# A change to a kernel

A Trainium2 kernel in raw Bass. Each change is traced through the code before it is run; then its result is given, and at the end why.

## The inputs

The reference program's inputs, by name, type and shape:

~~~text
x: float32 [2, 1024, 256]
cond_1024: float32 [2, 256]
L0_cond_weight: float32 [256, 256]
L0_ffn_w_gate: float32 [704, 256]
L0_ffn_w_up: float32 [704, 256]
L0_ffn_w_down: float32 [256, 704]
L1_cond_Wk: float32 [256, 768]
L1_cond_Wr: float32 [256, 768]
L1_ffn_router_w: float32 [32, 256]
L1_ffn_router_b: float32 [32]
L1_ffn_weights1: float32 [32, 256, 64]
L1_ffn_bias1: float32 [32, 64]
L1_ffn_weights2: float32 [32, 64, 256]
L1_ffn_bias2: float32 [32, 256]
~~~

## The kernel

This version passes the check below. Parts that the changes do not touch are left out, as marked.

~~~python
from contextlib import ExitStack
import concourse.bass as bass
from concourse import mybir
ALU = mybir.AluOpType
ACT = mybir.ActivationFunctionType
AX = mybir.AxisListType
F32 = mybir.dt.float32
F16 = mybir.dt.float16
BF16 = mybir.dt.bfloat16
I32 = mybir.dt.int32
P = 128
QB = 16
EXPONENT = 0x7F800000
ROUND = 1.5 * 2.0 ** 22
W_SCALE = 32.0
H_SCALE = 16.0
GATE_SCALE = W_SCALE * H_SCALE
FAR = 1e30
HIGH, LOW = 0, 1
PARTS = ((HIGH, HIGH), (HIGH, LOW), (LOW, HIGH))
NODE = 5
TRIO = 3
def build(nc, x, xt, condt, w_mod, w_gu, w_down, wk, wr, router, router_b, w1, b1, w2, b2, out):
    CH, _, KD, _ = xt.shape
    B = condt.shape[2]
    D = KD * P
    STEPS = P // B
    GU = w_gu.shape[1]
    FF = GU * 64
    KF = (FF + P - 1) // P
    FR = FF - (KF - 1) * P
    G3 = wk.shape[2]
    E = router.shape[2]
    HID = w1.shape[2]
    NB = HID // P
    GRP = 4
    NQ = NB // GRP
    PIECE = 3 * D
    W = KD * B
    REP = 13
    LANE = 2 * B
    BLOCK = 64
    RING = 512 // BLOCK
    SEED = 4
    with ExitStack() as ctx:
        def sb(name, shape, dt=F32):
            return ctx.enter_context(nc.sbuf_tensor(name, shape, dt))
        def bank(name):
            return ctx.enter_context(nc.psum_tensor(name, [P, 512], F32))
        def sem(name):
            return ctx.enter_context(nc.semaphore(name))
        gates = ctx.enter_context(nc.psum_tensor("gates", [P, 3, 512], F32))
        turn_a, turn_b = bank("turn_a"), bank("turn_b")
        mm_a, mm_b, mm_c = bank("mm_a"), bank("mm_b"), bank("mm_c")
        wq_s = sb("wq_s", [P, GU * D + KD * FF])
        wgu_t = sb("wgu_t", [P, KD, GU * P])
        wdown_t = sb("wdown_t", [P, KF, D])
        wmod_s = sb("wmod_s", [P, KD, D])
        wmod2 = sb("wmod2", [P, KD, D])
        wk_s = sb("wk_s", [P, KD, G3])
        wr_s = sb("wr_s", [P, KD, G3])
        wr_h = sb("wr_h", [P, 2, KD, G3], F16)
# ... lines 63 to 73 left out
        zeros = sb("zeros", [P, 512], F16)
# ... lines 75 to 82 left out
        x_s = sb("x_s", [P, D])
# ... lines 84 to 93 left out
        hq_t = sb("hq_t", [P, KF, P])
# ... lines 95 to 100 left out
        x1 = sb("x1", [P, 3, D])
        x1_t = sb("x1_t", [P, KD, P])
        xp_gf = sb("xp_gf", [P, KD, STEPS, 3 * B])
        xp_o = sb("xp_o", [P, STEPS, W])
        pace = sb("pace", [P, KD, B, TRIO])
        state = sb("state", [P, 2, 2, KD, B, TRIO], F16)
        fold = sb("fold", [P, W, NODE, 2])
        cells = sb("cells", [P, W, NODE])
# ... lines 109 to 123 left out
        consts, cleared, zeroed, ys_ready = sem("consts"), sem("cleared"), sem("zeroed"), sem("ys_ready")
# ... lines 125 to 131 left out
        gu_done, sig_ready, hh_ready = sem("gu_done"), sem("sig_ready"), sem("hh_ready")
        hq_ready, hq_turned, hq_kept = sem("hq_ready"), sem("hq_turned"), sem("hq_kept")
        down_done, x1_ready, x1_turned, x1_kept = sem("down_done"), sem("x1_ready"), sem("x1_turned"), sem("x1_kept")
        xp_done, xp_ready = sem("xp_done"), sem("xp_ready")
        gf_seeded, o_seeded = sem("gf_seeded"), sem("o_seeded")
        gf_done, o_done = sem("gf_done"), sem("o_done")
        gf_ready, o_ready, tc_ready = sem("gf_ready"), sem("o_ready"), sem("tc_ready")
        c_ready, u_kept, hi_ready, lo_ready = sem("c_ready"), sem("u_kept"), sem("hi_ready"), sem("lo_ready")
        logits_done, top_ready = sem("logits_done"), sem("top_ready")
        oh_turned, oht_ready = sem("oh_turned"), sem("oht_ready")
        hist_kept = sem("hist_kept")
        hid_done, hid_ready, hid_cast, hid_split = sem("hid_done"), sem("hid_ready"), sem("hid_cast"), sem("hid_split")
        y_cut = sem("y_cut")
# ... lines 145 to 150 left out
            pieces.append((w_down[:, k], GU * D + k * FF, FF, None, k))
        NW = len(pieces)
        GUW = NW - KD
        in_wq = [sem(f"in_wq_{i}") for i in range(NW)]
        block = ctx.enter_context(nc.Block())
        gu_tiles = [(n, min(4, GU - n)) for n in range(0, GU, 4)]
        gu_banks = (mm_a, mm_b, mm_c)
        hid_banks = (mm_a, mm_b, mm_a, mm_b)
        splits = [(w1_s[:, i * D:(i + 1) * D], w1_h[:, HIGH].rearrange("p k h -> p (k h)")[:, i * D:(i + 1) * D],
                   w1_h[:, LOW].rearrange("p k h -> p (k h)")[:, i * D:(i + 1) * D]) for i in range(KD * HID // D)]
        splits += [(w2_s[:, i * D:(i + 1) * D], w2_h[:, HIGH, i], w2_h[:, LOW, i]) for i in range(NB)]
        splits.insert(2, (router_s[:], router_h[:, HIGH].rearrange("p k e -> p (k e)"),
                          router_h[:, LOW].rearrange("p k e -> p (k e)")))
        split_places = (*range(0, 3), *range(11, 18), *range(40, 48), *range(49, 64))
        hidden_places = {28: (0, 0), 29: (0, 1), 32: (1, 0), 34: (1, 1), 37: (2, 0), 38: (2, 1), 42: (3, 0), 43: (3, 1)}
        hid_cast_places = {30: (0, 0), 31: (0, 1), 35: (1, 0), 36: (1, 1), 39: (2, 0), 40: (2, 1), 44: (3, 0), 45: (3, 1)}
        hid_split_places = {40: (0, 0), 41: (0, 1), 42: (1, 0), 43: (1, 1), 44: (2, 0), 46: (2, 1), 47: (3, 0), 49: (3, 1)}
        tail_banks = (mm_a, mm_b, mm_c, turn_a)
        xp_banks = (mm_a, mm_b, mm_c)
        h_parts = ((0, 2 * P, range(0, 2)), (2 * P, FF, range(2, KF)))
        def rows_of(f):
            return P if f < KF - 1 else FR
        def turn_banks(i):
            return (turn_a, turn_b) if i >= GUW else ((turn_a, mm_a), (mm_b, mm_c))[i % 2]
        @block.sync
        def _(sp):
            def load_wq(i):
                raw, at, w, _, _ = pieces[i]
                sp.dma_start(wq_s[:, at:at + w], raw).then_inc(in_wq[i], 16)
            sp.dma_start(cond_s[:], condt).then_inc(in_cond, 16)
            sp.dma_start(wmod_s[:], w_mod).then_inc(in_mod, 16)
            sp.dma_start(xt_s[:], xt[0]).then_inc(in_xt, 16)
            for i in range(GUW):
                load_wq(i)
            sp.dma_start(wr_s[:], wr).then_inc(in_wr, 16)
            for i in range(GUW, NW):
                load_wq(i)
            sp.dma_start(x_s[:], x[0]).then_inc(in_x, 16)
            sp.dma_start(wk_s[:], wk).then_inc(in_wk, 16)
            sp.dma_start(router_s[:], router.rearrange("p k e -> p (k e)")).then_inc(in_small, 16)
            sp.dma_start(rb_s[:], router_b).then_inc(in_small, 16)
            sp.dma_start(b1_s[:], b1).then_inc(in_small, 16)
            sp.dma_start(b2_s[:], b2).then_inc(in_small, 16)
            sp.dma_start(w1_s[:], w1.rearrange("p k h -> p (k h)")).then_inc(in_w1, 16)
            sp.dma_start(w2_s[:], w2.rearrange("p n d -> p (n d)")).then_inc(in_w2, 16)
            for n in range(1, CH):
                sp.wait_ge(xm_ready, n)
                sp.dma_start(xt_s[:], xt[n]).then_inc(in_xt, 16)
                sp.wait_ge(x1_ready, n)
                sp.dma_start(x_s[:], x[n]).then_inc(in_x, 16)
                if n >= 4:
                    sp.wait_ge(y_ready, n - 3)
                    sp.dma_start(out[n - 4], y_s[:]).then_inc(y_free, 16)
            for m in range(CH - 4, CH):
                sp.wait_ge(y_ready, m + 1)
                sp.dma_start(out[m], y_s[:]).then_inc(y_free, 16)
            sp.wait_ge(in_w1, 16)
            sp.wait_ge(in_w2, 16)
            sp.wait_ge(in_x, 16 * CH)
            sp.wait_ge(in_xt, 16 * CH)
            sp.wait_ge(y_free, 16 * CH)
        @block.gpsimd
        def _(pool):
            pool.memset(ones[:], 1.0).then_inc(consts, 1)
            pool.memset(spread[:], 1.0).then_inc(consts, 1)
            pool.iota(iota_m[:], pattern=[[1, E]], base=-E, channel_multiplier=0,
                      allow_small_or_imprecise_dtypes=True).then_inc(consts, 1)
            pool.wait_ge(consts, 3)
            pool.affine_select(out=ident[:], in_=ones[:], pattern=[[1, P]], compare_op=ALU.is_equal,
                               fill=0.0, base=0, channel_multiplier=-1).then_inc(consts, 1)
            pool.affine_select(out=spread[:E], in_=spread[:E], pattern=[[1, HID]], compare_op=ALU.is_ge,
                               fill=0.0, base=0, channel_multiplier=-(HID // E)).then_inc(consts, 1)
            pool.wait_ge(consts, 5)
            pool.affine_select(out=spread[:E], in_=spread[:E], pattern=[[-1, HID]], compare_op=ALU.is_ge,
                               fill=0.0, base=HID // E - 1, channel_multiplier=HID // E).then_inc(consts, 1)
            pool.wait_ge(consts, 6)
            pool.tensor_scalar(spread[:], spread[:], -1.0, FAR, ALU.add, ALU.mult).then_inc(consts, 1)
            pool.wait_ge(wr_high, 1)
            pool.tensor_tensor(wr_h[:, LOW], wr_s[:], wr_h[:, HIGH], ALU.subtract).then_inc(wr_split, 1)
        @block.tensor
        def _(pe):
            def modulated(n, k):
                if k == 0:
                    pe.wait_ge(xm_ready, n + 1)
                mm = pe.matmul(mm_a[:, :D], xm[:, k], wmod_s[:, k], start=(k == 0), stop=(k == KD - 1))
                if k == KD - 1:
                    mm.then_inc(mod_done, 1)
            def turn_weights(i):
                _, _, w, _, _ = pieces[i]
                src = (hq, hq_odd)[i % 2]
                pe.wait_ge(wq_ready, i + 1)
                if i >= 2:
                    pe.wait_ge(wq_kept, i if i > GUW else i - 1)
                for j in range((w + P - 1) // P):
                    rows = min(P, w - j * P)
                    tb = turn_banks(i)[j // 4]
                    mm = pe.transpose(tb[:rows, (j % 4) * P:(j % 4 + 1) * P], src[:, j * P:j * P + rows], ident[:])
                mm.then_inc(wq_turned, 1)
            def turn_oq(n):
                pe.wait_ge(oq_ready, n + 1)
                for k in range(KD):
                    mm = pe.transpose(turn_a[:, k * P:(k + 1) * P], oq[:, k * P:(k + 1) * P], ident[:])
                mm.then_inc(oq_turned, 1)
            def gate_up(n, i, part):
                (n0, w), bk = gu_tiles[i], gu_banks[i]
                if i == 0 and part == 0:
                    pe.wait_ge(oq_kept, n + 1)
                if w == 4:
                    a0, a1, ks, parts = part // 2 * D, part // 2 * D + D, (part % 2,), 4
                else:
                    a0, a1, ks, parts = part * P, (part + 1) * P, range(KD), 3
                for k in ks:
                    mm = pe.matmul(bk[:, a0:a1], oq_t[:, k], wgu_t[:, k, n0 * P + a0:n0 * P + a1],
                                   start=(k == 0), stop=(k == KD - 1))
                if part == parts - 1:
                    mm.then_inc(gu_done, 1)
            def turn_hq(n, part):
                pe.wait_ge(hq_ready, 2 * n + part + 1)
                if part == 1:
                    pe.wait_ge(hq_kept, 2 * n + 1)
                tiles = h_parts[part][2]
                for f in tiles:
                    rows, at = rows_of(f), (f - tiles[0]) * P
                    mm = pe.transpose(turn_a[:rows, at:at + P], hq[:, f * P:f * P + rows], ident[:])
                mm.then_inc(hq_turned, 1)
            def down(n, f):
                if f == 0:
                    pe.wait_ge(hq_kept, 2 * n + 2)
                rows = rows_of(f)
                mm = pe.matmul(mm_c[:, :D], hq_t[:rows, f], wdown_t[:rows, f], start=(f == 0), stop=(f == KF - 1))
                if f == KF - 1:
                    mm.then_inc(down_done, 1)
            def turn_x1(n):
                pe.wait_ge(x1_ready, n + 1)
                for k in range(KD):
                    mm = pe.transpose(turn_a[:, k * P:(k + 1) * P], x1[:, n % 3, k * P:(k + 1) * P], ident[:])
                mm.then_inc(x1_turned, 1)
            def x_product(n, g, m):
                if g == 0 and m == 0:
                    pe.wait_ge(x1_kept, n + 1)
                for k in range(KD):
                    mm = pe.matmul(xp_banks[g][:, m * P:(m + 1) * P], wk_s[:, k, g * D + m * P:g * D + (m + 1) * P],
                                   x1_t[:, k], start=(k == 0), stop=(k == KD - 1))
                if m == KD - 1:
                    mm.then_inc(xp_done, 1)
            def recurrent(c, s):
                col = s % RING * BLOCK
                st = c * STEPS + s
                def product(bk, lane, g, w, part, m, k):
                    sums = gates[:, bk, col:col + BLOCK].rearrange("p (r q) -> p r q", q=LANE)
                    return pe.matmul(sums[:, :REP, lane * B:(lane + 1) * B],
                                     wr_h[:, w, k, g * D + m * P:g * D + (m + 1) * P],
                                     state[:, s % 2, part, k, :, 1].unsqueeze(1).to_broadcast([P, REP, B]),
                                     start=False, stop=True, skip_group_check=True)
                def gf(w, part, m, k):
                    product(m, 0, 2, w, part, m, k)
                    return product(m, 1, 0, w, part, m, k)
                pe.wait_ge(hi_ready, KD * st + 1)
                if s % SEED == 0:
                    pe.wait_ge(gf_seeded, c * (STEPS // SEED) + s // SEED + 1)
                for m in range(KD):
                    gf(HIGH, HIGH, m, 0)
                    gf(LOW, HIGH, m, 0)
                pe.wait_ge(hi_ready, KD * st + 2)
                gf(HIGH, HIGH, 0, 1)
                gf(LOW, HIGH, 0, 1)
                for k in range(KD):
                    pe.wait_ge(lo_ready, KD * st + k + 1)
                    mm = gf(HIGH, LOW, 0, k)
                mm.then_inc(gf_done, 1)
                gf(HIGH, HIGH, 1, 1)
                gf(LOW, HIGH, 1, 1)
                for k in range(KD):
                    mm = gf(HIGH, LOW, 1, k)
                mm.then_inc(gf_done, 1)
                if st == 0:
                    pe.wait_ge(o_seeded, 1)
                elif s % SEED == 1 and s + SEED - 1 < STEPS:
                    pe.wait_ge(o_seeded, c * (STEPS // SEED) + s // SEED + 2)
                elif s == STEPS - 1 and c + 1 < CH:
                    pe.wait_ge(o_seeded, (c + 1) * (STEPS // SEED) + 1)
                for a, w in PARTS:
                    for m in range(KD):
                        for k in range(KD):
                            mm = product(2, m, 1, w, a, m, k)
                mm.then_inc(o_done, 1)
            def route(m):
                pe.wait_ge(hist_kept, (m + 1) * STEPS)
                for a, w in PARTS:
                    for k in range(KD):
                        mm = pe.matmul(turn_a[:, :E], hist[:, m % 2, a, k], router_h[:, w, k],
                                       start=(a + w + k == 0), stop=(a == LOW and k == KD - 1))
                mm.then_inc(logits_done, 1)
            def turn_onehot(m):
                pe.wait_ge(top_ready, m + 1)
                pe.transpose(turn_a[:E, :P], onehot[:], ident[:]).then_inc(oh_turned, 1)
            def out_bias(m):
                pe.wait_ge(oht_ready, m + 1)
                pe.matmul(turn_b[:, :D], oh_t[:], b2_s[:], start=True, stop=False, skip_group_check=True)
            def first(m, q, j, bk=None):
                b0 = (q * GRP + j) * P
                dst = (bk or hid_banks[q])[:, j * P:(j + 1) * P]
                if j == 0:
                    pe.wait_ge(oht_ready, m + 1)
                pe.matmul(dst, spread[:, b0:b0 + P], oh_tb[:], start=True, stop=False)
                for a, w in PARTS:
                    for k in range(KD):
                        mm = pe.matmul(dst, w1_h[:, w, k, b0:b0 + P], hist[:, m % 2, a, k], start=False,
                                       stop=(a == LOW and k == KD - 1))
                if j == GRP - 1:
                    mm.then_inc(hid_done, 1)
            def second(m, q, j):
                if j % 2 == 0:
                    pe.wait_ge(hid_split, 2 * (m * NQ + q) + j // 2 + 1)
                b0 = q * GRP + j
                for a, w in PARTS:
                    mm = pe.matmul(turn_b[:, :D], hid_h[:, a, q, j * P:(j + 1) * P], w2_h[:, w, b0], start=False,
                                   stop=(b0 == NB - 1 and a == LOW), skip_group_check=True)
                if b0 == NB - 1:
                    mm.then_inc(y_done, 1)
            first_places = (0, 1, 11, *range(13, 24), 32, 40, *range(42, 48), 49, *range(51, 57))
            def layer_one(n, s):
                if s in (0, 1):
                    modulated(n, s)
                elif s == 11:
                    turn_oq(n)
                elif 13 <= s < 24:
                    gate_up(n, (s - 13) // 4, (s - 13) % 4)
                elif s == 32:
                    turn_hq(n, 0)
                elif s == 40:
                    turn_hq(n, 1)
                elif 42 <= s < 48:
                    down(n, s - 42)
                elif s == 49:
                    turn_x1(n)
                elif 51 <= s < 57:
                    x_product(n, (s - 51) // 2, (s - 51) % 2)
# ... lines 389 to 406 left out
            def layer_two_rest(m, s):
                if 2 <= s < 10:
                    second(m, 2 + (s - 2) // GRP, (s - 2) % GRP)
            def layer_two_last(m, s):
                if s < 41 or s == 41:
                    layer_two(m, s)
                elif s == 42:
                    out_bias(m)
                elif 44 <= s < 60:
                    second(m, (s - 44) // GRP, (s - 44) % GRP)
            def idle(bk, count):
                for _ in range(count):
                    pe.matmul(bk[:], wr_h[:, HIGH, 0, :P], wr_h[:, HIGH, 0, :4 * P], start=True, stop=True)
            def background(c, s):
                n, m = c + 1, c - 1
                if c == 0 and s not in first_places:
                    idle(turn_b, 2)
                elif n == CH and s in first_places:
                    if s == 0:
                        pe.wait_ge(xp_ready, 3 * CH)
                    idle(mm_c, 2)
                elif 1 <= c and (2 <= s < 11 or s == 12 or 33 <= s < 40 or s in (49, 50)):
                    if s == 2:
                        pe.wait_ge(xp_ready, 3 * (c + 1))
                    elif s == 33 and n < CH:
                        pe.wait_ge(hh_ready, 3 * n + 3)
                    elif s == 49 and n < CH:
                        pe.wait_ge(x1_ready, n + 1)
                    idle(mm_c, 2 if s in (10, 12, 49) else 1)
                if n < CH:
                    if m >= 0 and s == 53:
                        pe.wait_ge(hid_ready, m * NQ + 4)
                    layer_one(n, s)
                if m >= 0:
                    if m >= 1:
                        layer_two_rest(m - 1, s)
                    if n < CH and s in (24, 28):
                        pe.wait_ge(hh_ready, 3 * n + (s - 24) // 4 + 1)
                    elif s == 33:
                        pe.wait_ge(hid_ready, m * NQ + 1)
                    elif s == 37:
                        pe.wait_ge(hid_ready, m * NQ + 2)
                    elif s == (48 if n < CH else 42) and m >= 1:
                        pe.wait_ge(y_cut, m)
                    elif s == 12:
                        if n < CH:
# ... lines 453 to 458 left out
            for b_ in range(3):
                pe.matmul(gates[:, b_], zeros[:, :P], zeros[:], start=True, stop=True).then_inc(zeroed, 1)
            pe.wait_ge(ys_ready, 1)
            pe.wait_ge(squared, 1)
            for k in range(KD):
                mm = pe.matmul(turn_b[:, :D], ys2_b[:, k], wmod2[:, k], start=(k == 0), stop=(k == KD - 1))
            mm.then_inc(var_done, 1)
            pe.wait_ge(in_mod, 16)
            for k in range(KD):
# ... lines 468 to 471 left out
            for i in range(GUW):
                turn_weights(i)
            pe.wait_ge(wq_kept, GUW)
            for i in range(len(gu_tiles)):
                for part in range(min(4, gu_tiles[i][1])):
                    gate_up(0, i, part)
            for i in range(GUW, NW):
                turn_weights(i)
            pe.wait_ge(wq_kept, NW)
            pe.wait_ge(wr_split, 1)
            idle(turn_b, 20)
            turn_hq(0, 0)
            idle(turn_b, 8)
            turn_hq(0, 1)
            for f in range(KF):
                down(0, f)
            turn_x1(0)
            pe.wait_ge(in_wk, 16)
            for g in range(3):
# ... lines 491 to 498 left out
            turn_onehot(m)
            pe.wait_ge(y_cut, m)
            out_bias(m)
            for q in range(NQ):
# ... lines 503 to 510 left out
        def _(act):
# ... lines 512 to 524 left out
                    a = act.activation(wdown_t[:FR, 5, cols], b1_[:FR, P:2 * P], ACT.Copy)
                a.then_inc(wq_kept, 1)
            def keep_oq(n):
                act.wait_ge(oq_turned, n + 1)
                act.activation(oq_t[:].rearrange("p k t -> p (k t)"), turn_a[:, :D], ACT.Copy).then_inc(oq_kept, 1)
            def sigmoid(n, i):
                (n0, w), bk = gu_tiles[i], gu_banks[i]
                act.wait_ge(gu_done, 3 * n + i + 1)
                act.activation(sig[:, n0 * 64:(n0 + w) * 64].rearrange("p (j r) -> p j r", r=64),
                               bk[:, :w * P].rearrange("p (j r) -> p j r", r=P)[:, :, :64],
                               ACT.Sigmoid).then_inc(sig_ready, 1)
            def keep_hq(n, part):
                act.wait_ge(hq_turned, 2 * n + part + 1)
                if part == 0:
                    a = act.activation(hq_t[:, :2].rearrange("p f t -> p (f t)"), turn_a[:, :2 * P], ACT.Copy)
                else:
                    act.activation(hq_t[:, 2:5].rearrange("p f t -> p (f t)"), turn_a[:, :3 * P], ACT.Copy)
                    a = act.activation(hq_t[:FR, 5], turn_a[:FR, 3 * P:4 * P], ACT.Copy)
                a.then_inc(hq_kept, 1)
            def keep_x1(n):
                act.wait_ge(x1_turned, n + 1)
                act.activation(x1_t[:].rearrange("p k t -> p (k t)"), turn_a[:, :D], ACT.Copy).then_inc(x1_kept, 1)
            def keep_xp(n, g, m=None):
                if m != 1:
                    act.wait_ge(xp_done, 3 * n + g + 1)
                if g == 2:
                    a = act.activation(xp_gf[:, m].rearrange("p t (q b) -> p q b t", b=B)[:, ::2],
                                       xp_banks[g][:, m * P:(m + 1) * P].rearrange("p (b t) -> p b t", b=B).unsqueeze(1)
                                       .to_broadcast([P, 2, B, STEPS]), ACT.Copy, scale=2 * GATE_SCALE)
                else:
                    dst = xp_gf[:, :, :, B:2 * B].rearrange("p m t b -> p m b t") if g == 0 else \
                        xp_o[:].rearrange("p t (m b) -> p m b t", m=KD)
                    a = act.activation(dst, xp_banks[g][:, :D].rearrange("p (m b t) -> p m b t", m=KD, b=B), ACT.Copy,
                                       scale=GATE_SCALE)
                if m != 0:
                    a.then_inc(xp_ready, 1)
            def gate_functions(c, s):
                col = s % RING * BLOCK
                st = c * STEPS + s
                for m in range(KD):
                    act.wait_ge(gf_done, KD * st + m + 1)
                    act.activation(fold[:, m * B:(m + 1) * B].rearrange("p b i q -> p b (i q)")[:, :, 4:7],
                                   gates[:, m, col:col + 3 * B].rearrange("p (q b) -> p b q", b=B), ACT.Sigmoid,
                                   scale=1.0 / GATE_SCALE).then_inc(gf_ready, 1)
                act.wait_ge(c_ready, KD * st + 1)
                act.activation(pace[:, 0, :, 0], cells[:, :B, NODE - 1], ACT.Tanh)
                act.wait_ge(o_done, st + 1)
                act.activation(pace[:, :, :, 1], gates[:, 2, col:col + W].rearrange("p (k b) -> p k b", b=B), ACT.Sigmoid,
                               scale=1.0 / GATE_SCALE).then_inc(o_ready, 1)
                act.wait_ge(c_ready, KD * st + 2)
                act.activation(pace[:, 1, :, 0], cells[:, B:, NODE - 1], ACT.Tanh).then_inc(tc_ready, 1)
            def keep_onehot(m):
                act.wait_ge(oh_turned, m + 1)
                act.activation(oh_tb[:E], turn_a[:E, :P], ACT.Copy)
                act.activation(oh_t[:], turn_a[:E, :P], ACT.Copy).then_inc(oht_ready, 1)
            def hidden(m, q, part, bk=None):
                if part == 0:
                    act.wait_ge(hid_done, m * NQ + q + 1)
                for j in range(2 * part, 2 * part + 2):
                    b0 = q * GRP + j
                    a = act.activation(hid[:, q, j * P:(j + 1) * P], (bk or hid_banks[q])[:, j * P:(j + 1) * P], ACT.Relu,
                                       bias=b1_s[:, b0:b0 + 1])
                if part == 1:
                    a.then_inc(hid_ready, 1)
            def hidden_high(m, q, part):
                at = slice(part * GRP // 2 * P, (part + 1) * GRP // 2 * P)
                act.wait_ge(hid_ready, m * NQ + q + 1)
                act.activation(hid_h[:, HIGH, q, at], hid[:, q, at], ACT.Copy).then_inc(hid_cast, 1)
            def cut_y(m):
                act.wait_ge(y_done, m + 1)
                act.activation(y_r[:], turn_b[:, :D], ACT.Relu, scale=1.0 / (GATE_SCALE * W_SCALE)).then_inc(y_cut, 1)
            def keep_state(st):
                act.wait_ge(lo_ready, KD * (st + 1))
                c, s = divmod(st - 1, STEPS)
                act.activation(hist[:, c % 2, :, :, s::STEPS].rearrange("p a k b -> p (a k) b"),
                               state[:, st % 2, :, :, :, 1].rearrange("p a k b -> p (a k) b"), ACT.Copy).then_inc(hist_kept, 1)
            def split_high(i):
                src, high, _ = splits[i]
                if i == 0:
                    act.wait_ge(in_w1, 16)
                elif i == 2:
                    act.wait_ge(in_small, 64)
                elif i == len(splits) - NB:
                    act.wait_ge(in_w2, 16)
                act.activation(high, src, ACT.Copy, scale=W_SCALE).then_inc(w_high, 1)
            def background(c, s):
                n, m = c + 1, c - 1
# ... lines 612 to 628 left out
                if c == 0:
                    if s in split_places:
                        split_high(split_places.index(s))
                    if s == 2:
                        act.activation(b1_s[:], b1_s[:], ACT.Copy, scale=GATE_SCALE).then_inc(scaled, 1)
                        act.activation(b2_s[:], b2_s[:], ACT.Copy, scale=GATE_SCALE * W_SCALE).then_inc(scaled, 1)
                if m >= 0:
                    if s == 16:
# ... lines 637 to 684 left out
        def _(v):
            links = [0]
            def linked(op):
                op.then_inc(chain, 1)
                links[0] += 1
                return links[0]
            def quantise(k, after, src, dst, a0, a1):
                nb0, nb1 = a0 // QB, a1 // QB
                nb = nb1 - nb0
                xn, unit, near = q_xn[:, a0:a1], q_unit[:, a0:a1], q_near[:, a0:a1]
                def blocks(t):
                    return t.rearrange("p (n q) -> p n q", q=QB)
                def each(t):
                    return t[:, nb0:nb1].unsqueeze(2).to_broadcast([P, nb, QB])
# ... lines 699 to 716 left out
            LAST = 8
            o_link, h_link, gs_link = [0], [0, 0], [0, 0, 0]
            def weights_quantised(i):
                _, at, w, _, _ = pieces[i]
                v.wait_ge(in_wq[i], 16)
                after = links[0]
                for k in range(LAST):
                    after = quantise(k, after, wq_s[:, at:at + w], None, 0, w)
                if i >= 2:
                    v.wait_ge(wq_turned, i - 1)
                quantise(LAST, after, None, (hq, hq_odd)[i % 2][:, :w], 0, w).then_inc(wq_ready, 1)
            def modulate(n):
                v.wait_ge(in_xt, 16 * (n + 1))
                v.tensor_tensor(xm[:].rearrange("p k (b t) -> p (k b) t", b=B),
                                xt_s[:].rearrange("p k (b t) -> p (k b) t", b=B),
                                ys[:].rearrange("p k b -> p (k b)").unsqueeze(2).to_broadcast([P, W, STEPS]),
                                ALU.mult).then_inc(xm_ready, 1)
            def demodulate(n):
                v.wait_ge(mod_done, n + 1)
                o_link[0] = linked(v.tensor_tensor(o_s[:], mm_a[:, :D], demod[:], ALU.mult))
            def quantise_o(k):
                done = quantise(k, o_link[0], o_s[:], oq[:], 0, D)
                if k == LAST:
                    done.then_inc(oq_ready, 1)
                else:
                    o_link[0] = done
            def swiglu(n, i, part):
                (n0, w), bk = gu_tiles[i], gu_banks[i]
                f = slice(n0 * 64, (n0 + w) * 64)
                both = bk[:, :w * P].rearrange("p (j r) -> p j r", r=P)
                if part == 0:
                    v.wait_ge(sig_ready, 3 * n + i + 1)
                    gs_link[i] = linked(v.tensor_tensor(gs[:, f].rearrange("p (j r) -> p j r", r=64), both[:, :, :64],
                                                        sig[:, f].rearrange("p (j r) -> p j r", r=64), ALU.mult))
                else:
                    v.wait_ge(chain, gs_link[i])
                    v.tensor_tensor(hh[:, f].rearrange("p (j r) -> p j r", r=64), both[:, :, 64:],
                                    gs[:, f].rearrange("p (j r) -> p j r", r=64), ALU.mult).then_inc(hh_ready, 1)
            def quantise_h(n, p, k):
                a0, a1, _ = h_parts[p]
                if k == 0:
                    v.wait_ge(hh_ready, 3 * n + (1, 3)[p])
                    h_link[p] = links[0]
                done = quantise(k, h_link[p], hh[:, a0:a1], hq[:, a0:a1], a0, a1)
                if k == LAST:
                    done.then_inc(hq_ready, 1)
                else:
                    h_link[p] = done
            def residual(n):
                v.wait_ge(in_x, 16 * (n + 1))
                v.wait_ge(down_done, n + 1)
                v.tensor_tensor(x1[:, n % 3], mm_c[:, :D], x_s[:], ALU.add).then_inc(x1_ready, 1)
            def seed_gf(s):
                at = s % RING * BLOCK
                v.tensor_copy(gates[:, :KD, at:at + SEED * BLOCK].rearrange("p m (a r) -> p m a r", r=BLOCK)[:, :, :, :3 * B],
                              xp_gf[:, :, s:s + SEED]).then_inc(gf_seeded, 1)
            def seed_o(s):
                at = s % RING * BLOCK
                v.tensor_copy(gates[:, 2, at:at + SEED * BLOCK].rearrange("p (a r) -> p a r", r=BLOCK)[:, :, :W],
                              xp_o[:, s:s + SEED]).then_inc(o_seeded, 1)
            def high_part(at, k):
                v.scalar_tensor_tensor(state[:, at, HIGH, k, :, 1], pace[:, k, :, 1], H_SCALE, pace[:, k, :, 0], ALU.mult,
                                       ALU.mult).then_inc(hi_ready, 1)
            def low_part(at, k):
                def run(t):
                    return t.rearrange("p b i -> p (b i)")[:, :B * TRIO - 1]
                v.tensor_tensor_scan(run(state[:, at, LOW, k]), run(pace[:, k]), run(state[:, at, HIGH, k]), H_SCALE, ALU.mult,
                                     ALU.subtract).then_inc(lo_ready, 1)
            def cell(c, s):
                st = c * STEPS + s
                ahead = s + SEED if s % SEED == 0 and s + SEED < STEPS else 0 if s == STEPS - 2 and c + 1 < CH else None
                for m in range(KD):
                    v.wait_ge(gf_ready, KD * st + m + 1)
                    if m == 0:
                        v.wait_ge(u_kept, st + 1)
                    half = fold[:, m * B:(m + 1) * B].rearrange("p b i q -> p (b i) q")
                    v.tensor_tensor_scan(cells[:, m * B:(m + 1) * B].rearrange("p b i -> p (b i)"), half[:, :, 0], half[:, :, 1],
                                         0.0, ALU.subtract, ALU.mult).then_inc(c_ready, 1)
                if ahead is not None:
                    if ahead == 0:
                        v.wait_ge(xp_ready, 3 * (c + 2))
                    seed_gf(ahead)
                at = (s + 1) % 2
                v.wait_ge(o_ready, st + 1)
                high_part(at, 0)
                v.wait_ge(tc_ready, st + 1)
                high_part(at, 1)
                for k in range(KD):
                    v.wait_ge(hi_ready, KD * (st + 1) + k + 1)
                    low_part(at, k)
                v.wait_ge(c_ready, KD * (st + 1))
                v.tensor_copy(fold[:, :, 1, 0], cells[:, :, NODE - 2]).then_inc(u_kept, 1)
                if ahead is not None:
                    seed_o(ahead)
            def route(m, k):
                if k == 0:
                    v.wait_ge(logits_done, m + 1)
                    at = linked(v.scalar_tensor_tensor(logits[:], turn_a[:, :E], 1.0 / GATE_SCALE, rb_s[:], ALU.mult, ALU.add))
                    v.wait_ge(chain, at)
                    o_top[0] = linked(v.tensor_reduce(top[:], logits[:], AX.X, ALU.max))
                elif k == 1:
                    v.wait_ge(chain, o_top[0])
                    o_top[0] = linked(v.scalar_tensor_tensor(cand[:], logits[:], top[:, 0:1], iota_m[:], ALU.is_equal, ALU.mult))
                else:
                    v.wait_ge(chain, o_top[0])
                    at = linked(v.tensor_reduce(first_i[:], cand[:], AX.X, ALU.min))
                    v.wait_ge(chain, at)
                    v.tensor_scalar(onehot[:], iota_m[:], first_i[:, 0:1], None, ALU.is_equal).then_inc(top_ready, 1)
            o_top = [0]
            def finish(m):
                v.wait_ge(y_cut, m + 1)
                if m:
                    v.wait_ge(y_free, 16 * m)
                v.tensor_tensor(y_s[:], y_r[:], x1[:, m % 3], ALU.add).then_inc(y_ready, 1)
            def split_low(i):
                src, high, low = splits[i]
                v.wait_ge(w_high, i + 1)
                v.scalar_tensor_tensor(low, src, W_SCALE, high, ALU.mult, ALU.subtract).then_inc(w_split, 1)
            def split_hid(m, q, part):
                at = slice(part * GRP // 2 * P, (part + 1) * GRP // 2 * P)
                v.wait_ge(hid_cast, 2 * (m * NQ + q) + part + 1)
                v.tensor_tensor(hid_h[:, LOW, q, at], hid[:, q, at], hid_h[:, HIGH, q, at], ALU.subtract).then_inc(hid_split, 1)
            steps_o = {3: (0,), 4: (1, 2), 5: (3,), 6: (4,), 7: (5,), 8: (6,), 9: (7,), 10: (8,)}
            steps_g = {18: (0, 0), 19: (0, 1), 22: (1, 0), 23: (1, 1), 25: (2, 0), 26: (2, 1)}
# ... lines 841 to 843 left out
            def background(c, s):
# ... lines 845 to 863 left out
                if m >= 0:
# ... lines 865 to 870 left out
                    elif s == 61 and m == CH - 2:
                        finish(m)
            v.memset(zeros[:], 0.0).then_inc(cleared, 1)
            v.memset(oh_tb[:], 0.0)
            clear = linked(v.memset(fold[:], 0.0))
# ... lines 876 to 892 left out
            v.wait_ge(chain, at)
            v.engine_nop().then_inc(lo_ready, KD)
            v.engine_nop().then_inc(hi_ready, KD)
            v.memset(fold[:, :, 1, 1], 1.0)
# ... lines 897 to 899 left out
            v.tensor_scalar(fold[:, :, 1, 0], cond_s[:].rearrange("p k b -> p (k b)"), 0.5, 0.5, ALU.mult,
                            ALU.add).then_inc(u_kept, 1)
            v.wait_ge(var_done, 1)
            at = linked(v.tensor_scalar(dvar[:], turn_b[:, :D], 1e-8, None, ALU.add))
# ... lines 904 to 925 left out
            for p in range(2):
                for k in range(LAST + 1):
                    quantise_h(0, p, k)
            modulate(1)
            residual(0)
            v.wait_ge(xp_ready, 3)
            v.wait_ge(zeroed, 3)
            seed_gf(0)
            seed_o(0)
            for c in range(CH):
                for s in range(STEPS):
                    cell(c, s)
                    background(c, s)
# ... lines 939 to 944 left out
def kernel(**inputs):
# ... lines 946 to 950 left out
    B, S, D = x.shape
    CH, T = S * B // P, P // B
    KD = D // P
    xc = x.reshape(B, CH, T, D).transpose(1, 0, 2, 3).reshape(CH, P, D)
    FF = a["L0_ffn_w_gate"].shape[0]
    gu = np.concatenate([a["L0_ffn_w_gate"].reshape(FF // 64, 64, D), a["L0_ffn_w_up"].reshape(FF // 64, 64, D)], axis=1)
    E, _, H = a["L1_ffn_weights1"].shape
    def halves(w):
        return w.reshape(KD, P, -1).transpose(1, 0, 2)
# ... lines 960 to 977 left out
    args = [nc.dram_tensor(f"in_{k}", v.shape, mybir.dt.from_np(v.dtype), kind="ExternalInput").ap() for k, v in laid.items()]
    args.append(nc.dram_tensor("out", (CH, P, D), F32, kind="ExternalOutput").ap())
# ... lines 980 to 984 left out
~~~

## The check

Each version is built for the chip and then run in the instruction-level simulator with its race detector on. The run must end, and the outputs must be finite and agree with the reference within bounds. A version can fail by a data race, a semaphore race, a deadlock, NaN or inf, wrong values, a read of memory that it has not written, or a refusal by the build. The simulator fills memory that was never written with NaN and refuses most reads of bytes that still belong to an earlier tile.

## Change 1, to the kernel above

~~~diff
--- before.py
+++ after.py
@@ -49,9 +49,10 @@
             return ctx.enter_context(nc.psum_tensor(name, [P, 512], F32))
         def sem(name):
             return ctx.enter_context(nc.semaphore(name))
-        gates = ctx.enter_context(nc.psum_tensor("gates", [P, 3, 512], F32))
+        gates = ctx.enter_context(nc.psum_tensor("gates", [P, 4, 512], F32))
         turn_a, turn_b = bank("turn_a"), bank("turn_b")
-        mm_a, mm_b, mm_c = bank("mm_a"), bank("mm_b"), bank("mm_c")
+        mm_a, mm_b = bank("mm_a"), bank("mm_b")
+        spare = gates[:, 3]
         wq_s = sb("wq_s", [P, GU * D + KD * FF])
         wgu_t = sb("wgu_t", [P, KD, GU * P])
         wdown_t = sb("wdown_t", [P, KF, D])
@@ -135,7 +136,7 @@
         xp_done, xp_ready = sem("xp_done"), sem("xp_ready")
         gf_seeded, o_seeded = sem("gf_seeded"), sem("o_seeded")
         gf_done, o_done = sem("gf_done"), sem("o_done")
-        gf_ready, o_ready, tc_ready = sem("gf_ready"), sem("o_ready"), sem("tc_ready")
+        gf_ready, tc_ready = sem("gf_ready"), sem("tc_ready")
         c_ready, u_kept, hi_ready, lo_ready = sem("c_ready"), sem("u_kept"), sem("hi_ready"), sem("lo_ready")
         logits_done, top_ready = sem("logits_done"), sem("top_ready")
         oh_turned, oht_ready = sem("oh_turned"), sem("oht_ready")
@@ -154,8 +155,9 @@
         in_wq = [sem(f"in_wq_{i}") for i in range(NW)]
         block = ctx.enter_context(nc.Block())
         gu_tiles = [(n, min(4, GU - n)) for n in range(0, GU, 4)]
-        gu_banks = (mm_a, mm_b, mm_c)
-        hid_banks = (mm_a, mm_b, mm_a, mm_b)
+        gu_banks = (mm_a, mm_b, mm_a)
+        first_gu_banks = (mm_a, mm_b, spare)
+        hid_banks = (mm_b, mm_a, mm_b, mm_a)
         splits = [(w1_s[:, i * D:(i + 1) * D], w1_h[:, HIGH].rearrange("p k h -> p (k h)")[:, i * D:(i + 1) * D],
                    w1_h[:, LOW].rearrange("p k h -> p (k h)")[:, i * D:(i + 1) * D]) for i in range(KD * HID // D)]
         splits += [(w2_s[:, i * D:(i + 1) * D], w2_h[:, HIGH, i], w2_h[:, LOW, i]) for i in range(NB)]
@@ -165,13 +167,13 @@
         hidden_places = {28: (0, 0), 29: (0, 1), 32: (1, 0), 34: (1, 1), 37: (2, 0), 38: (2, 1), 42: (3, 0), 43: (3, 1)}
         hid_cast_places = {30: (0, 0), 31: (0, 1), 35: (1, 0), 36: (1, 1), 39: (2, 0), 40: (2, 1), 44: (3, 0), 45: (3, 1)}
         hid_split_places = {40: (0, 0), 41: (0, 1), 42: (1, 0), 43: (1, 1), 44: (2, 0), 46: (2, 1), 47: (3, 0), 49: (3, 1)}
-        tail_banks = (mm_a, mm_b, mm_c, turn_a)
-        xp_banks = (mm_a, mm_b, mm_c)
+        tail_banks = (mm_a, mm_b, spare, turn_a)
+        xp_banks = (mm_a[:, :D], mm_a[:, D:], mm_b[:, :D])
         h_parts = ((0, 2 * P, range(0, 2)), (2 * P, FF, range(2, KF)))
         def rows_of(f):
             return P if f < KF - 1 else FR
         def turn_banks(i):
-            return (turn_a, turn_b) if i >= GUW else ((turn_a, mm_a), (mm_b, mm_c))[i % 2]
+            return (turn_a, turn_b) if i >= GUW else ((turn_a, mm_a), (mm_b, spare))[i % 2]
         @block.sync
         def _(sp):
             def load_wq(i):
@@ -252,7 +254,7 @@
                     mm = pe.transpose(turn_a[:, k * P:(k + 1) * P], oq[:, k * P:(k + 1) * P], ident[:])
                 mm.then_inc(oq_turned, 1)
             def gate_up(n, i, part):
-                (n0, w), bk = gu_tiles[i], gu_banks[i]
+                (n0, w), bk = gu_tiles[i], (gu_banks if n else first_gu_banks)[i]
                 if i == 0 and part == 0:
                     pe.wait_ge(oq_kept, n + 1)
                 if w == 4:
@@ -277,7 +279,7 @@
                 if f == 0:
                     pe.wait_ge(hq_kept, 2 * n + 2)
                 rows = rows_of(f)
-                mm = pe.matmul(mm_c[:, :D], hq_t[:rows, f], wdown_t[:rows, f], start=(f == 0), stop=(f == KF - 1))
+                mm = pe.matmul(mm_b[:, :D], hq_t[:rows, f], wdown_t[:rows, f], start=(f == 0), stop=(f == KF - 1))
                 if f == KF - 1:
                     mm.then_inc(down_done, 1)
             def turn_x1(n):
@@ -296,15 +298,18 @@
             def recurrent(c, s):
                 col = s % RING * BLOCK
                 st = c * STEPS + s
-                def product(bk, lane, g, w, part, m, k):
-                    sums = gates[:, bk, col:col + BLOCK].rearrange("p (r q) -> p r q", q=LANE)
-                    return pe.matmul(sums[:, :REP, lane * B:(lane + 1) * B],
-                                     wr_h[:, w, k, g * D + m * P:g * D + (m + 1) * P],
+                def product(bk, at, g, w, part, m, k):
+                    sums = gates[:, bk, col + at:col + at + LANE * REP].rearrange("p (r q) -> p r q", q=LANE)
+                    return pe.matmul(sums[:, :, :B], wr_h[:, w, k, g * D + m * P:g * D + (m + 1) * P],
                                      state[:, s % 2, part, k, :, 1].unsqueeze(1).to_broadcast([P, REP, B]),
                                      start=False, stop=True, skip_group_check=True)
+                def g_of(w, part, m, k):
+                    return product(m, 0, 2, w, part, m, k)
+                def f_of(w, part, m, k):
+                    return product(m, B, 0, w, part, m, k)
                 def gf(w, part, m, k):
-                    product(m, 0, 2, w, part, m, k)
-                    return product(m, 1, 0, w, part, m, k)
+                    g_of(w, part, m, k)
+                    return f_of(w, part, m, k)
                 pe.wait_ge(hi_ready, KD * st + 1)
                 if s % SEED == 0:
                     pe.wait_ge(gf_seeded, c * (STEPS // SEED) + s // SEED + 1)
@@ -314,26 +319,26 @@
                 pe.wait_ge(hi_ready, KD * st + 2)
                 gf(HIGH, HIGH, 0, 1)
                 gf(LOW, HIGH, 0, 1)
-                for k in range(KD):
-                    pe.wait_ge(lo_ready, KD * st + k + 1)
-                    mm = gf(HIGH, LOW, 0, k)
-                mm.then_inc(gf_done, 1)
+                pe.wait_ge(lo_ready, KD * st + 1)
+                gf(HIGH, LOW, 0, 0)
+                g_of(HIGH, LOW, 1, 0)
+                pe.wait_ge(lo_ready, KD * st + 2)
+                gf(HIGH, LOW, 0, 1).then_inc(gf_done, 1)
+                f_of(HIGH, LOW, 1, 0)
                 gf(HIGH, HIGH, 1, 1)
                 gf(LOW, HIGH, 1, 1)
-                for k in range(KD):
-                    mm = gf(HIGH, LOW, 1, k)
-                mm.then_inc(gf_done, 1)
+                gf(HIGH, LOW, 1, 1).then_inc(gf_done, 1)
                 if st == 0:
                     pe.wait_ge(o_seeded, 1)
                 elif s % SEED == 1 and s + SEED - 1 < STEPS:
                     pe.wait_ge(o_seeded, c * (STEPS // SEED) + s // SEED + 2)
                 elif s == STEPS - 1 and c + 1 < CH:
                     pe.wait_ge(o_seeded, (c + 1) * (STEPS // SEED) + 1)
-                for a, w in PARTS:
-                    for m in range(KD):
+                for m in range(KD):
+                    for a, w in PARTS:
                         for k in range(KD):
-                            mm = product(2, m, 1, w, a, m, k)
-                mm.then_inc(o_done, 1)
+                            mm = product(2 + m, 0, 1, w, a, m, k)
+                    mm.then_inc(o_done, 1)
             def route(m):
                 pe.wait_ge(hist_kept, (m + 1) * STEPS)
                 for a, w in PARTS:
@@ -424,24 +429,34 @@
                 elif n == CH and s in first_places:
                     if s == 0:
                         pe.wait_ge(xp_ready, 3 * CH)
-                    idle(mm_c, 2)
-                elif 1 <= c and (2 <= s < 11 or s == 12 or 33 <= s < 40 or s in (49, 50)):
+                    elif s == 32:
+                        pe.wait_ge(hid_ready, m * NQ + 1)
+                    elif s == 40:
+                        pe.wait_ge(hid_ready, m * NQ + 3)
+                    idle(mm_b, 2)
+                elif c and (2 <= s < 11 or s == 12):
                     if s == 2:
                         pe.wait_ge(xp_ready, 3 * (c + 1))
-                    elif s == 33 and n < CH:
-                        pe.wait_ge(hh_ready, 3 * n + 3)
-                    elif s == 49 and n < CH:
+                    idle(mm_b, 2 if s in (10, 12) else 1)
+                elif c and 33 <= s < 40:
+                    if s == 33 and m >= 1:
+                        pe.wait_ge(y_cut, m)
+                    idle(turn_b, 1)
+                elif c and n < CH and s in (49, 50):
+                    if s == 49:
                         pe.wait_ge(x1_ready, n + 1)
-                    idle(mm_c, 2 if s in (10, 12, 49) else 1)
+                    idle(mm_b, 2 if s == 49 else 1)
                 if n < CH:
-                    if m >= 0 and s == 53:
+                    if m >= 0 and s == 42:
+                        pe.wait_ge(hid_ready, m * NQ + 3)
+                    elif m >= 0 and s == 51:
                         pe.wait_ge(hid_ready, m * NQ + 4)
                     layer_one(n, s)
                 if m >= 0:
                     if m >= 1:
                         layer_two_rest(m - 1, s)
                     if n < CH and s in (24, 28):
-                        pe.wait_ge(hh_ready, 3 * n + (s - 24) // 4 + 1)
+                        pe.wait_ge(hh_ready, 3 * n + (s - 24) // 4 + 2)
                     elif s == 33:
                         pe.wait_ge(hid_ready, m * NQ + 1)
                     elif s == 37:
@@ -481,6 +496,8 @@
             pe.wait_ge(wr_split, 1)
             idle(turn_b, 20)
             turn_hq(0, 0)
+            pe.wait_ge(hh_ready, 3)
+            pe.matmul(spare, zeros[:, :P], zeros[:], start=True, stop=True).then_inc(zeroed, 1)
             idle(turn_b, 8)
             turn_hq(0, 1)
             for f in range(KF):
@@ -528,7 +545,7 @@
                 act.wait_ge(oq_turned, n + 1)
                 act.activation(oq_t[:].rearrange("p k t -> p (k t)"), turn_a[:, :D], ACT.Copy).then_inc(oq_kept, 1)
             def sigmoid(n, i):
-                (n0, w), bk = gu_tiles[i], gu_banks[i]
+                (n0, w), bk = gu_tiles[i], (gu_banks if n else first_gu_banks)[i]
                 act.wait_ge(gu_done, 3 * n + i + 1)
                 act.activation(sig[:, n0 * 64:(n0 + w) * 64].rearrange("p (j r) -> p j r", r=64),
                                bk[:, :w * P].rearrange("p (j r) -> p j r", r=P)[:, :, :64],
@@ -546,7 +563,7 @@
                 act.activation(x1_t[:].rearrange("p k t -> p (k t)"), turn_a[:, :D], ACT.Copy).then_inc(x1_kept, 1)
             def keep_xp(n, g, m=None):
                 if m != 1:
-                    act.wait_ge(xp_done, 3 * n + g + 1)
+                    act.wait_ge(xp_done, 3 * n + max(g + 1, 2))
                 if g == 2:
                     a = act.activation(xp_gf[:, m].rearrange("p t (q b) -> p q b t", b=B)[:, ::2],
                                        xp_banks[g][:, m * P:(m + 1) * P].rearrange("p (b t) -> p b t", b=B).unsqueeze(1)
@@ -554,7 +571,7 @@
                 else:
                     dst = xp_gf[:, :, :, B:2 * B].rearrange("p m t b -> p m b t") if g == 0 else \
                         xp_o[:].rearrange("p t (m b) -> p m b t", m=KD)
-                    a = act.activation(dst, xp_banks[g][:, :D].rearrange("p (m b t) -> p m b t", m=KD, b=B), ACT.Copy,
+                    a = act.activation(dst, xp_banks[g].rearrange("p (m b t) -> p m b t", m=KD, b=B), ACT.Copy,
                                        scale=GATE_SCALE)
                 if m != 0:
                     a.then_inc(xp_ready, 1)
@@ -566,13 +583,12 @@
                     act.activation(fold[:, m * B:(m + 1) * B].rearrange("p b i q -> p b (i q)")[:, :, 4:7],
                                    gates[:, m, col:col + 3 * B].rearrange("p (q b) -> p b q", b=B), ACT.Sigmoid,
                                    scale=1.0 / GATE_SCALE).then_inc(gf_ready, 1)
-                act.wait_ge(c_ready, KD * st + 1)
-                act.activation(pace[:, 0, :, 0], cells[:, :B, NODE - 1], ACT.Tanh)
-                act.wait_ge(o_done, st + 1)
-                act.activation(pace[:, :, :, 1], gates[:, 2, col:col + W].rearrange("p (k b) -> p k b", b=B), ACT.Sigmoid,
-                               scale=1.0 / GATE_SCALE).then_inc(o_ready, 1)
-                act.wait_ge(c_ready, KD * st + 2)
-                act.activation(pace[:, 1, :, 0], cells[:, B:, NODE - 1], ACT.Tanh).then_inc(tc_ready, 1)
+                for m in range(KD):
+                    act.wait_ge(o_done, KD * st + m + 1)
+                    act.activation(pace[:, m, :, 1], gates[:, 2 + m, col:col + B], ACT.Sigmoid,
+                                   scale=1.0 / GATE_SCALE)
+                    act.wait_ge(c_ready, KD * st + m + 1)
+                    act.activation(pace[:, m, :, 0], cells[:, m * B:(m + 1) * B, NODE - 1], ACT.Tanh).then_inc(tc_ready, 1)
             def keep_onehot(m):
                 act.wait_ge(oh_turned, m + 1)
                 act.activation(oh_tb[:E], turn_a[:E, :P], ACT.Copy)
@@ -741,7 +757,7 @@
                 else:
                     o_link[0] = done
             def swiglu(n, i, part):
-                (n0, w), bk = gu_tiles[i], gu_banks[i]
+                (n0, w), bk = gu_tiles[i], (gu_banks if n else first_gu_banks)[i]
                 f = slice(n0 * 64, (n0 + w) * 64)
                 both = bk[:, :w * P].rearrange("p (j r) -> p j r", r=P)
                 if part == 0:
@@ -765,15 +781,15 @@
             def residual(n):
                 v.wait_ge(in_x, 16 * (n + 1))
                 v.wait_ge(down_done, n + 1)
-                v.tensor_tensor(x1[:, n % 3], mm_c[:, :D], x_s[:], ALU.add).then_inc(x1_ready, 1)
+                v.tensor_tensor(x1[:, n % 3], mm_b[:, :D], x_s[:], ALU.add).then_inc(x1_ready, 1)
             def seed_gf(s):
                 at = s % RING * BLOCK
                 v.tensor_copy(gates[:, :KD, at:at + SEED * BLOCK].rearrange("p m (a r) -> p m a r", r=BLOCK)[:, :, :, :3 * B],
                               xp_gf[:, :, s:s + SEED]).then_inc(gf_seeded, 1)
             def seed_o(s):
                 at = s % RING * BLOCK
-                v.tensor_copy(gates[:, 2, at:at + SEED * BLOCK].rearrange("p (a r) -> p a r", r=BLOCK)[:, :, :W],
-                              xp_o[:, s:s + SEED]).then_inc(o_seeded, 1)
+                v.tensor_copy(gates[:, 2:, at:at + SEED * BLOCK].rearrange("p m (a r) -> p m a r", r=BLOCK)[:, :, :, :B],
+                              xp_o[:, s:s + SEED].rearrange("p a (m b) -> p m a b", b=B)).then_inc(o_seeded, 1)
             def high_part(at, k):
                 v.scalar_tensor_tensor(state[:, at, HIGH, k, :, 1], pace[:, k, :, 1], H_SCALE, pace[:, k, :, 0], ALU.mult,
                                        ALU.mult).then_inc(hi_ready, 1)
@@ -797,10 +813,9 @@
                         v.wait_ge(xp_ready, 3 * (c + 2))
                     seed_gf(ahead)
                 at = (s + 1) % 2
-                v.wait_ge(o_ready, st + 1)
-                high_part(at, 0)
-                v.wait_ge(tc_ready, st + 1)
-                high_part(at, 1)
+                for k in range(KD):
+                    v.wait_ge(tc_ready, KD * st + k + 1)
+                    high_part(at, k)
                 for k in range(KD):
                     v.wait_ge(hi_ready, KD * (st + 1) + k + 1)
                     low_part(at, k)
@@ -929,7 +944,7 @@
             modulate(1)
             residual(0)
             v.wait_ge(xp_ready, 3)
-            v.wait_ge(zeroed, 3)
+            v.wait_ge(zeroed, 4)
             seed_gf(0)
             seed_o(0)
             for c in range(CH):
~~~

### Trace

1. The diff, hunk by hunk.
- `gates` grows to 4 banks, `mm_c` goes, and `spare = gates[:, 3]`.
- `o_ready` goes.
- `gu_banks`, `first_gu_banks`, `hid_banks`, `tail_banks`, `xp_banks` and `turn_banks` get new banks.
- `gate_up`, `sigmoid` and `swiglu` choose banks by `n`. `down` and `residual` use `mm_b`.
- `recurrent`: new slice arithmetic, new product order, o sums in banks 2 and 3, `o_done` twice per step.
- PE `background`: idle banks and waits on `hid_ready`, `y_cut` and `hh_ready`.
- Prologue: a fourth zeroing matmul, and `zeroed` waited at 4.
- `keep_xp` waits `max(g + 1, 2)`.
- `gate_functions` and `cell` change for `pace` and `tc_ready`, `seed_o` for banks 2 and 3.

2. PSUM space. 4 + `turn_a`, `turn_b`, `mm_a`, `mm_b` = 8 banks, the whole 16 KiB per partition. It fits exactly.

3. Shapes. Places run to 63 and `gate_up` tiles are 2·D = 512 wide, so STEPS = 64, B = 2, D = 256, KD = 2. In `product`, `LANE * REP` = 4·13 = 52. With `at` = 2 and `col` = 448 the slice ends at 502, inside the bank. Lane 0 writes columns 0,1,4,5,…; lane B writes 2,3,6,7,…, as before. ACT reads `col:col + 3 * B`, columns 0-5, giving g, f, g. Correct.

4. Does any product go missing? For m=1: the first loop does HIGH and LOW weights with k=0, then `g_of(HIGH, LOW, 1, 0)`, `f_of(HIGH, LOW, 1, 0)`, then three `gf` with k=1. All six pairs are present. For m=0 the six are there before the first `gf_done`; the following `f_of` is in bank 1, while ACT reads bank 0. No bank conflict.

5. The o sums. `product(2 + m, 0, 1, …)` writes columns 0,1 of bank 2+m, and ACT reads `gates[:, 2 + m, col:col + B]`. `seed_o` writes `[P, 2, 4, 2]` from `xp_o` rearranged to the same shape. While ACT reads bank 2 after `o_done` 2·st+1, PE writes bank 3. Bank 2 is next written in step st+1 after `hi_ready`, which follows `tc_ready`, which follows the read.

6. Does `seed_o` collide in banks 2 or 3? It comes after both `tc_ready`, so PE's o sums and ACT's reads of that step are over. PE in step s+1 writes banks 0 and 1 until it waits `o_seeded`: s=1 waits 2, s=57 waits 16 in chunk 0, s=63 waits 17. ACT's next read of them follows `o_done`. Ordered.

7. Who makes bank 3 valid? Its PSUM bits matter because `start=False` adds only where the bit is set. `pe.matmul(spare, zeros…, start=True)` covers all 512 columns. It runs after `hh_ready` 3, so `swiglu(0, 2, 1)` and the sigmoid before it have read the bank. `zeroed` reaches 4 before the first seed. Can PE hang there? `turn_hq(0, 0)` already needed the printed `quantise_h` loop. That loop's p=1 waits `hh_ready` 3 on Vector itself, so the increments precede the loop. Closed.

8. `pace` is now written earlier: the sigmoid waits only `o_done`, not `c_ready`. Could `low_part` of st−1 still be reading `pace[:, 0]`? PE waited `lo_ready` 2·st+1 and 2·st+2 before its o sums of st, and those are the completions of both low parts of cell st−1. At st=0 the `engine_nop` supplies KD. The read is finished.

9. Does `tc_ready` cover the sigmoid without its own increment? The Trainium skill's PSUM page states that ScalarE's queue is strict FIFO, and the tanh follows it. `high_part(at, k)` waits 2·st+k+1. The o wait before the c wait makes no cycle: Vector's scans need only `gf_ready` and `u_kept`.

10. `mm_a` in layer one. `gate_up(n, 2)` at s=21 overwrites what `gate_up(n, 0)` wrote, with no wait of its own. Is `swiglu(n, 0, 1)` done? It is in Vector's background 19. PE's `recurrent(c, 21)` waited `hi_ready` from `cell(c, 20)`, later on Vector's FIFO. Closed by that wait.

11. Layer two banks. Taking the places that `hidden_places` implies: q=0 (`mm_b`) at 24 waits `hh_ready` 3n+2, covering swiglu tile 1. q=1 (`mm_a`) at 28 waits 3n+3, covering tile 2, whose swiglu is at 26. q=2 (`mm_b`) at 33 waits `hid_ready` of q=0; q=3 (`mm_a`) at 37 that of q=1. `down` in `mm_b` at 42 waits q=2's; `x_product` in `mm_a` at 51 waits q=3's, read at 43. Each awaited event lies on an earlier place of its engine.

12. `x_product`. g=0 and g=1 share `mm_a`. Each m group finishes before the next `start=True`, so cleared bits harm no open sum, and the data stays. ACT may not read g=0 while PE writes g=1: `max(g + 1, 2)` closes that. g=1 ends at PE place 54. An ACT call at place 53 is satisfiable, since `recurrent(c, 54)` needs only cell 53; a call at 52 would stall for ever. The ACT places are left out; g=0 formerly ended at 52, so a later call fits, but this is not shown. g=2 in `mm_b` follows `x1_ready` through `turn_x1`. `modulated` at s=0 follows `gf_seeded`, itself behind `xp_ready` 3(c+1).

13. Idle matmuls. `mm_b` at 2-12 follows `xp_ready`. `turn_b` at 33-39 falls between `second` ending at 9 and `out_bias` at 48 or 42; its reader is `cut_y(m − 1)`, covered by `y_cut` m at 33. The place of `cut_y` in ACT is left out; `y_done` comes at 9. At 49 `x1_ready` covers `residual`. For n=CH, 32 and 40 wait q=0 and q=2 in `mm_b`, and later idles meet no reader.

14. Tail. `spare` holds q=2; `first` waits `oht_ready`, behind `hist_kept` of the last step, so ACT's gate reads are over. `mm_a` was last read by hidden q=3, covered by `hid_split` in `second`.

15. Forecast. No printed line yields a fault. The riskiest new access is the sigmoid write to `pace[:, m, :, 1]` before `c_ready`, closed by `pe.wait_ge(lo_ready, KD * st + 2)`. What remains is a possible hang if an omitted ACT place of `keep_xp` or `cut_y` is too early or late. A pass is expected.

Verdict before the run: it passes the check (chance of passing: 84 in 100).

### Result

The version passed the check. It also gave the right result on a Trainium2 chip.

## Why change 1 passed

A near version failed with a data race:

~~~text
PsumBankConflict: PSUM bank conflict (core 0): PE WRITE(gates) and the earlier DVE WRITE(gates) both use PSUM bank 0, partitions 0-31, and nothing orders them: the earlier instruction is DVE instruction #119 and engine PE is only synchronized with DVE instructions through #118.
Prior Instruction I-61777 : DVE TensorCopy out=[dt.float32@gates_set+52:[[1536, 128], [1024, 2], [64, 4], [1, 2]]] in=[dt.float32@xp_o_set:[[256, 128], [2, 2], [4, 4], [1, 2]]]  update:S[o_seeded]++1
[cut]
~~~

From that version to this one (the hunks that bear on the fault; 11 others are left out):

~~~diff
--- before.py
+++ after.py
@@ -43,5 +43,4 @@
     RING = 512 // BLOCK
     SEED = 4
-    O_AT, O_KEPT = 4 * B, 2 * B * REP
     with ExitStack() as ctx:
         def sb(name, shape, dt=F32):
@@ -51,7 +50,8 @@
         def sem(name):
             return ctx.enter_context(nc.semaphore(name))
-        gates = ctx.enter_context(nc.psum_tensor("gates", [P, 3, 512], F32))
+        gates = ctx.enter_context(nc.psum_tensor("gates", [P, 4, 512], F32))
         turn_a, turn_b = bank("turn_a"), bank("turn_b")
-        mm_a, mm_b, mm_c = bank("mm_a"), bank("mm_b"), bank("mm_c")
+        mm_a, mm_b = bank("mm_a"), bank("mm_b")
+        spare = gates[:, 3]
         wq_s = sb("wq_s", [P, GU * D + KD * FF])
         wgu_t = sb("wgu_t", [P, KD, GU * P])
@@ -337,5 +338,5 @@
                     for a, w in PARTS:
                         for k in range(KD):
-                            mm = product(2 * m, O_AT, 1, w, a, m, k)
+                            mm = product(2 + m, 0, 1, w, a, m, k)
                     mm.then_inc(o_done, 1)
             def route(m):
@@ -486,4 +497,6 @@
             idle(turn_b, 20)
             turn_hq(0, 0)
+            pe.wait_ge(hh_ready, 3)
+            pe.matmul(spare, zeros[:, :P], zeros[:], start=True, stop=True).then_inc(zeroed, 1)
             idle(turn_b, 8)
             turn_hq(0, 1)
@@ -573,5 +586,5 @@
                 for m in range(KD):
                     act.wait_ge(o_done, KD * st + m + 1)
-                    act.activation(pace[:, m, :, 1], gates[:, 2 * m, col + O_KEPT:col + O_KEPT + B], ACT.Sigmoid,
+                    act.activation(pace[:, m, :, 1], gates[:, 2 + m, col:col + B], ACT.Sigmoid,
                                    scale=1.0 / GATE_SCALE)
                     act.wait_ge(c_ready, KD * st + m + 1)
@@ -776,5 +789,5 @@
             def seed_o(s):
                 at = s % RING * BLOCK
-                v.tensor_copy(gates[:, ::2, at:at + SEED * BLOCK].rearrange("p m (a r) -> p m a r", r=BLOCK)[:, :, :, O_KEPT:O_KEPT + B],
+                v.tensor_copy(gates[:, 2:, at:at + SEED * BLOCK].rearrange("p m (a r) -> p m a r", r=BLOCK)[:, :, :, :B],
                               xp_o[:, s:s + SEED].rearrange("p a (m b) -> p m a b", b=B)).then_inc(o_seeded, 1)
             def high_part(at, k):
@@ -932,5 +945,5 @@
             residual(0)
             v.wait_ge(xp_ready, 3)
-            v.wait_ge(zeroed, 3)
+            v.wait_ge(zeroed, 4)
             seed_gf(0)
             seed_o(0)
~~~

The riskiest place is the o seed next to PE's early products. In each step `recurrent` writes banks 0 and 1 through `gf`, after a wait on `gf_seeded` where `s % SEED == 0`; in the steps that wait for `o_seeded`, that wait comes only before the o sums. Here `seed_o` writes `gates[:, 2:, ...]` and the sums go to `product(2 + m, 0, 1, w, a, m, k)`. So Vector's o seed touches only banks 2 and 3, which PE enters after `pe.wait_ge(o_seeded, ...)`.

The near version seeded `gates[:, ::2, ...]` and used `product(2 * m, O_AT, 1, ...)`, banks 0 and 2. Its message shows that: a DVE write at offset 52 with a step of 1024 over two banks, updating `o_seeded`, against a PE write in bank 0. PE was synchronized only through DVE #118, likely `seed_gf`; the seed is #119. The source starts at `xp_o_set` with no offset, so it is a seed for s = 0, likely the first. The PE instruction is cut away; likely it is a `gf` product.

The rule comes from the message and the Trainium skill's PSUM page: two engines may not be unordered in one bank and quadrant, even at disjoint columns. The fourth bank is usable because the `spare` matmul sets its written bits and Vector waits `zeroed` at 4.

The trace in hindsight. The forecast was right. Step 6 decided it: PE writes only banks 0 and 1 before it waits for `o_seeded`; its waits recount to 2, 16 and 17. Step 7 closed the validity of bank 3. Step 11 took the places of layer two's products from `hidden_places`, since `layer_two` is left out. Step 12 left the ACT place of `keep_xp` open, and step 13 that of `cut_y`; the pass settles that neither hangs. Step 9 leaned on ScalarE's FIFO for the sigmoid that no longer increments; the simulator accepted it, and the chip run gave the right result.

To carry over. When PSUM sums or their seeds move to another bank, list every write that the other engine makes to that bank before the wait on the seed's semaphore; disjoint columns of one bank and quadrant do not separate two engines.
